# A change to a kernel

A Trainium2 kernel in raw Bass. Each change is traced through the code before it is run; then its result is given, and at the end why.

## The inputs

The reference program's inputs, by name, type and shape:

~~~text
x: float32 [16, 256, 256]
ctx_1024: float32 [16, 77, 256]
g_xattn: float32 [1]
g_ffn: float32 [1]
L0_xattn_ln1_g: float32 [256]
L0_xattn_ln1_b: float32 [256]
L0_xattn_ln2_g: float32 [256]
L0_xattn_ln2_b: float32 [256]
L0_xattn_Wq: float32 [256, 1024]
L0_xattn_Wkv: float32 [256, 2048]
L0_xattn_Wo: float32 [1024, 256]
L0_ffn_router_w: float32 [256, 16]
L0_ffn_router_bias: float32 [16]
L0_ffn_expert_gate_w: float32 [15, 256, 128]
L0_ffn_expert_up_w: float32 [15, 256, 128]
L0_ffn_expert_down_w: float32 [15, 128, 256]
L0_ffn_conv_w: float32 [128, 256, 3]
L0_ffn_shared_up_w: float32 [256, 128]
L0_ffn_shared_down_w: float32 [128, 256]
~~~

## The kernel

This version passes the check below. Parts that the changes do not touch are left out, as marked.

~~~python
from contextlib import ExitStack
from collections import namedtuple
import concourse.bass as bass
from concourse import mybir
F32 = mybir.dt.float32
F32R = mybir.dt.float32r
ACT = mybir.ActivationFunctionType
ALU = mybir.AluOpType
AX = mybir.AxisListType
P = 128
HALF = P // 2
NOWHERE = 1e9
def group(**parts):
    return namedtuple("Group", list(parts))(**parts)
def build(nc, x, ctx_in, g_xattn, g_ffn, ln1_g, ln1_b, ln2_g, ln2_b, Wq, Wkv, Wo,
          router_w, router_bias, gate_w, up_w, down_w, conv_w, sh_up, sh_down, out):
    B, SQ, D = x.shape
    SC = ctx_in.shape[1]
    INNER = Wq.shape[1]
    DH = HALF
    H = INNER // DH
    PAIRS = H // 2
    KD = D // P
    QT = SQ // P
    NT = B * QT
    SKV = SQ + SC
    SKVE = SKV + SKV % 2
    KT = [(i * P, min(P, SKV - i * P)) for i in range((SKV + P - 1) // P)]
    NKT = len(KT)
    EPS = 1e-5
    SCALE = 1.0 / float(DH) ** 0.5
    assert NKT == 3 and KD == 2 and QT == 2
    with ExitStack() as keep:
        X = keep.enter_context(nc.sbuf_tensor("X", [P, NT, D], F32))
        ident = keep.enter_context(nc.sbuf_tensor("ident", [P, P], F32))
        tanh_g = keep.enter_context(nc.sbuf_tensor("tanh_g", [P, 2], F32))
        E = router_w.shape[1]
        TILES = (2 * B * SQ + E * (P - 1)) // P
# ... lines 39 to 50 stand in the diff
            exp.sync(sp, att.sync(sp))
        @block.gpsimd
        def _(pool):
            exp.gpsimd(pool, att.gpsimd(pool))
        @block.scalar
        def _(act):
            exp.scalar(act, att.scalar(act))
        @block.vector
        def _(dve):
            exp.vector(dve, att.vector(dve))
        @block.tensor
        def _(pe):
            exp.tensor(pe, att.tensor(pe))
def routing_state(nc, keep, s):
    B, D, SQ, KD, QT, NT, E = (s[n] for n in "B D SQ KD QT NT E".split())
    U32 = mybir.dt.uint32
    def sb(name, shape, dt=F32):
        return keep.enter_context(nc.sbuf_tensor(name, shape, dt))
    def sem(name):
        return keep.enter_context(nc.semaphore(name))
    I, KS_ = s["sh_up"].shape[1], s["conv_w"].shape[2]
    assert I == P and NT * E == 512
    return group(
        I=I, KS_=KS_,
        w_cv=sb("w_cv", [P, KS_, KD, I]), w_su=sb("w_su", [P, KD, I]), w_sd=sb("w_sd", [P, D]),
        w_rt=sb("w_rt", [P, KD, E]), bias=sb("bias", [P, E]),
        tri=sb("tri", [P, P]), all_ones=sb("all_ones", [P, P]), e_iota=sb("e_iota", [P, E]),
        row_id=sb("row_id", [P, NT]), own_row=sb("own_row", [P, s["TILES"]]),
# ... lines 79 to 92 stand in the diff
    I, KS_ = kept.I, kept.KS_
    PAD = KS_ - 1
    U32 = mybir.dt.uint32
    I32 = mybir.dt.int32
    def sb(name, shape, dt=F32):
        return c.enter_context(nc.sbuf_tensor(name, shape, dt))
    def sem(name):
        return c.enter_context(nc.semaphore(name))
    w_gu = sb("w_gu", [P, NE, KD, 2, I])
    w_dn = sb("w_dn", [P, NE, D])
    yg = sb("yg", [P, 4, 2, D])
    ys = sb("ys", [P, 4, D])
    xT = sb("xT", [P, 2, D])
# ... lines 106 to 116 stand in the diff
    w_top = kept.w_top
    w_id = kept.w_id
# ... lines 119 to 131 stand in the diff
    silu_done = sem("silu_done")
    gated_ready = sem("gated_ready")
    pads_set = sem("pads_set")
    ex_ready = sem("ex_ready")
# ... lines 136 to 138 left out
    shift_ready = sem("shift_ready")
# ... lines 140 to 157 left out
    stored = sem("stored")
    EARLY = 10
    LAST = TILES + 3
# ... lines 161 to 175 stand in the diff
            items += [("reads", n) for n in reads.get(i, ())]
            if i == 7:
                items.append(("weights", slice(WEIGHED, NT)))
        assert att.last_step == N + 19
        shared = EARLY
        loads, sums, stores = ([(4 * b + 20 + n, b) for b in range(B)] for n in (6, 9, 11))
        items.append(("first_tiles", 0))
        for i in range(LAST):
            items.append(("tile", i))
            if i % 8 == 0 and EARLY + i // 8 == shared:
                if i:
                    items.append(("gate", shared - 1))
# ... lines 188 to 194 left out
        for kind, when in (("load", loads), ("sum", sums), ("store", stores)):
            while when:
                items.append((kind, when.pop(0)[1]))
        return items
# ... lines 199 to 201 left out
    def follow(attend, does):
        for kind, i in ORDER:
            if kind == "attend":
                attend(i)
# ... lines 206 to 211 stand in the diff
            sp.dma_start(w_gu[:, :, k, 0, :], gate_w[:, rows, :].rearrange("e p i -> p e i")).then_inc(exp_in, 16)
            sp.dma_start(w_gu[:, :, k, 1, :], up_w[:, rows, :].rearrange("e p i -> p e i")).then_inc(exp_in, 16)
        sp.dma_start(w_dn[:], down_w.rearrange("e i d -> i e d")).then_inc(exp_in, 16)
        def load(i):
            sp.dma_start(xs[:, i % 4], slots_x[i * P:(i + 1) * P, :]).then_inc(xs_in[i % 4], 16)
        def first_tiles(_):
            sp.wait_ge(att.ov_full, att.N)
            sp.wait_ge(att.y_full, att.N)
            sp.wait_ge(route_exp, 4)
            for done in kept.scattered:
                sp.wait_ge(done, 16 * NT)
            for i in range(4):
                load(i)
        def tile(i):
            if i + 4 < TILES:
# ... lines 227 to 229 left out
                load(i + 4)
        results = routed_y[0:2 * NT * P, :].rearrange("(i t p) d -> p t i d", i=2, p=P)
        rows_out = out.rearrange("b (q p) d -> p (b q) d", p=P)
        def load_results(b):
# ... lines 234 to 237 left out
                    sp.wait_ge(final, t - 3)
                sp.dma_start(yg[:, t % 4], results[:, t]).then_inc(yg_in[t % 4], 16)
        def store(b):
# ... lines 241 to 247 stand in the diff
        pool.memset(pool_carrier[:], 0.0).then_inc(pads_set, 1)
        def tile(i):
            if not live(i, 4, TILES)[3]:
# ... lines 251 to 256 left out
            else:
                pool.wait_ge(pads_set, 2)
            pool.tensor_tensor(pool_carrier[:], kept.e_iota[:, 0:1], kept.e_iota[:, 0:1], ALU.add).then_inc(carried, 1)
# ... lines 260 to 297 stand in the diff
                for t in range(QT):
                    n = QT * m + t
# ... lines 300 to 305 stand in the diff
            nc.scalar.activation(ex[:, tiles, :], ex[:, tiles, :], ACT.Exp).then_inc(route_exp, 1)
            nc.scalar.activation(e2[:, tiles], e2[:, tiles], ACT.Exp).then_inc(route_exp, 1)
        def tile(i):
            on = live(i, 4, TILES)
            if on[1]:
# ... lines 311 to 314 left out
                nc.scalar.activation(act_e[:, m % 2, :], pg[m % 2][:, 0:I], ACT.Silu).then_inc(esilu, 1)
            if on[2]:
# ... lines 317 to 320 left out
                nc.scalar.activation(heT[:, m % 2, :], ph, ACT.Copy).then_inc(heT_ready, 1)
            if on[3]:
                m = i - 3
                act.wait_ge(ey_full, m + 1)
# ... lines 325 to 331 stand in the diff
        def then(ins):
# ... lines 333 to 341 stand in the diff
            nc.vector.scalar_tensor_tensor(h_shift[:, tl], kept.h_mv[:, tl, 0], -1.0, kept.h_rstd[:, tl],
# ... lines 343 to 354 stand in the diff
                dve.wait_ge(scaled, m + 1)
                for t in range(QT):
                    n = QT * m + t
                    last = nc.vector.scalar_tensor_tensor(X[:, n, :], pys[:, t * D:(t + 1) * D], tanh_g[:, 1:2],
                                                          X[:, n, :], ALU.mult, ALU.add)
                last.then_inc(shared_added, 1)
        def weights(tl):
# ... lines 362 to 369 stand in the diff
            tt(ex[:, tl, :], kept.logits[:, tl, :], over_e(kept.best[:, tl, 0]), ALU.subtract).then_inc(ex_ready, 1)
            then(ts(w_id[:, tl, :], kept.choice[:, tl, :], float(E - 1), None, ALU.is_equal))
            dve.wait_ge(route_exp, 2 * parts[0])
            then(nc.vector.tensor_reduce(z_sum[:, tl], ex[:, tl, :], AX.X, ALU.add))
            then(nc.vector.scalar_tensor_tensor(den[:, tl], z_sum[:, tl], 1e-6, e2[:, tl], ALU.mult, ALU.add))
            then(ts(den[:, tl], den[:, tl], 1.0, None, ALU.add))
            then(nc.vector.reciprocal(den[:, tl], den[:, tl]))
            then(ts(w_top[:, tl, 0], den[:, tl], tanh_g[:, 1:2], None, ALU.mult))
            then(tt(w_top[:, tl, 1], w_top[:, tl, 0], e2[:, tl], ALU.mult))
            then(tt(w_id[:, tl, :], w_id[:, tl, :], w_top[:, tl, :], ALU.mult))
            tt(w_top[:, tl, :], w_top[:, tl, :], w_id[:, tl, :], ALU.subtract)
# ... lines 381 to 383 left out
            ts(x_mul[:, tl], x_mul[:, tl], 1.0, None, ALU.add).then_inc(mul_ready, 1)
        def tile(i):
            on = live(i, 4, TILES)
# ... lines 387 to 395 left out
            if on[1]:
# ... lines 397 to 400 left out
                tt(he[:, m % 2, :], pg[m % 2][:, I:2 * I], act_e[:, m % 2, :], ALU.mult).then_inc(he_ready, 1)
        def add(t, i):
            return nc.vector.scalar_tensor_tensor(X[:, t, :], yg[:, t % 4, i, :], w_top[:, t, i:i + 1],
                                                  X[:, t, :], ALU.mult, ALU.add)
        def combine(b):
            dve.wait_ge(shared_added, b + 1)
            for t in range(QT * b, QT * (b + 1)):
                dve.wait_ge(yg_in[t % 4], 16 * (t // 4 + 1))
                add(t, 0).then_inc(first_added, 1)
# ... lines 410 to 416 stand in the diff
            pe.wait_ge(free, last // len(att.pj) + 2)
# ... lines 418 to 443 stand in the diff
                pe.wait_ge(gated_ready, m + 1)
                if m:
                    pe.wait_ge(shared_added, m)
                else:
                    pe.wait_ge(att.y_read, B)
                for t in range(QT):
                    last = nc.tensor.matmul(pys[:, t * D:(t + 1) * D], gated[:, m % 2, t * P:(t + 1) * P],
                                            kept.w_sd[:], start=True, stop=True)
                last.then_inc(down_full, 1)
# ... lines 453 to 456 left out
        def first_tiles(_):
            pe.wait_ge(exp_in, 16 * (2 * KD + 1))
            pe.wait_ge(att.exped, 4 * att.N)
            pe.wait_ge(att.pt_lo, 2 * att.N)
            pe.wait_ge(att.pt_hi, att.N)
        def tile(i):
            on = live(i, 4, TILES)
# ... lines 464 to 485 left out
            if on[2]:
# ... lines 487 to 490 left out
                nc.tensor.transpose(ph, he[:, m % 2, :], ident[:]).then_inc(heT_full, 1)
            if on[3]:
                m = i - 3
                e = expert_of(m % 4)
                pe.wait_ge(heT_ready, m + 1)
                if m:
                    pe.wait_ge(ey_ready, m)
# ... lines 498 to 507 stand in the diff
    UNROLL = 2 * PAIRS
    LAG_S, LAG_T, LAG_AV, LAG_Y = 1, 2, 3, 3
    V_STEPS = {0: 0, 1: 1, 2: 2, 4: 3, 5: 4, 6: 5}
# ... lines 511 to 516 left out
    def sb(name, shape, dt=F32):
        return c.enter_context(nc.sbuf_tensor(name, shape, dt))
    def sem(name):
        return c.enter_context(nc.semaphore(name))
    def banks(name, n):
        return [c.enter_context(nc.psum_tensor(f"{name}{i}", [P, 512], F32)) for i in range(n)]
# ... lines 523 to 537 left out
    V = sb("V", [P, NKT, INNER])
# ... lines 539 to 542 left out
    PT = sb("PT", [P, 2, NKT, 2 * SQ])
    OT_hl = sb("OT_hl", [P, 2, 2, SQ], F32R)
# ... lines 545 to 554 left out
    h_turned = sb("h_turned", [P, KD, SQ])
# ... lines 556 to 575 left out
        wo = weights.enter_context(nc.sbuf_tensor("wo", [P, 2, PAIRS, D], F32R))
    pj = banks("pj", 2)
    st = [c.enter_context(nc.psum_tensor(f"st{i}", [P, 2, 512], F32)) for i in range(2)]
    ov = banks("ov", 1)[0]
    yb = banks("yb", 1)[0]
# ... lines 581 to 604 left out
    pj_free = [sem(f"pj_free{i}") for i in range(len(pj))]
# ... lines 606 to 614 left out
    pt_lo = sem("pt_lo")
    pt_hi = sem("pt_hi")
    ov_full = sem("ov_full")
    ot_hi = sem("ot_hi")
    ot_lo = sem("ot_lo")
    y_full = sem("y_full")
    y_read = sem("y_read")
    h_var = sem("h_var")
    h_std = sem("h_std")
# ... lines 624 to 629 stand in the diff
    ranks_read = sem("ranks_read")
    slots_ready = sem("slots_ready")
    second_ready = sem("second_ready")
    pool_steps = sem("pool_steps")
    cv_full = sem("cv_full")
    STATS, VAR, ROWS, TURN, LOGITS, PICK, RANK, PAGES, SLOTS, SECOND = 13, 14, 16, 17, 19, 22, 22, 23, 26, 27
# ... lines 636 to 651 left out
        for kind, i in fills(n):
# ... lines 653 to 656 left out
    def filled(kind, per, bb, off):
        size, a_batch = len(pj), in_loop // 2
        if isinstance(bb, int):
            n = number[kind, per * bb + off]
            return n, pj[n % size], pj_free[n % size], n // size + 1
        n = number[kind, 2 * per + off]
        assert number[kind, 4 * per + off] == n + 2 * a_batch
        return (a_batch * (bb - 2) + n, pj[n % size], pj_free[n % size],
                a_batch // size * (bb - 2) + (n // size + 1))
# ... lines 666 to 681 left out
    def known(v):
        return not isinstance(v, int) or v >= 1
# ... lines 684 to 691 left out
    def phase(bb, u, has, f):
        if (u - f) % PAIRS or not has(f):
            return None
        j = bb + (u - f) // PAIRS
        return j, ((u - f) // PAIRS) % 2
# ... lines 697 to 701 left out
    def route_vector(dve, bb, u, has):
        tt, ts, stt = nc.vector.tensor_tensor, nc.vector.tensor_scalar, nc.vector.scalar_tensor_tensor
# ... lines 704 to 712 left out
        at = phase(bb, u, has, STATS)
# ... lines 714 to 725 left out
        at = phase(bb, u, has, ROWS)
        if at:
# ... lines 728 to 737 left out
            nc.vector.tensor_copy(h_send[:, v, :, D], tiles_of(kept.row_id, j)).then_inc(h_rows, 1)
        at = phase(bb, u, has, PICK)
        if at:
# ... lines 741 to 759 left out
            tt(seen[:, v, 2, :], seen[:, v, 1, :], picks[:, v, 1, :], ALU.add).then_inc(picks_ready, 1)
        at = phase(bb, u, has, PAGES)
# ... lines 762 to 776 left out
        at = phase(bb, u, has, SLOTS)
# ... lines 778 to 790 left out
        at = phase(bb, u, has, SECOND)
# ... lines 792 to 798 left out
        at = phase(bb, u, has, LOGITS)
# ... lines 800 to 805 left out
        at = phase(bb, u, has, RANK)
# ... lines 807 to 811 left out
    def route_columns_free(pe, bb, u, has):
        for k in range(KD):
            at = phase(bb, u, has, TURN + k + 1)
            if at:
                pe.wait_ge(h_read, KD * at[0] + k + 1)
        at = phase(bb, u, has, LOGITS + 1)
        if at:
            pe.wait_ge(route_in[LOGITS], at[0] + 1)
        at = phase(bb, u, has, RANK + 1)
        if at:
            pe.wait_ge(ranks_read, at[0] + 1)
        if isinstance(bb, int) and bb == 0 and 7 <= u < 7 + kept.KS_:
            pe.wait_ge(kept.cv_ready, u - 6)
    def route_pool(pool, bb, u, has):
        at = phase(bb, u, has, VAR)
# ... lines 827 to 834 left out
        for i, f in enumerate((SLOTS, SECOND)):
# ... lines 836 to 842 left out
            for t in range(QT):
                pool.indirect_dma_start(
                    out=slots_x, out_offset=bass.IndirectOffsetOnAxis(ap=slot_i[:, v, t, i:i + 1], axis=0),
                    in_=h_send[:, v, t, :], in_offset=None).then_inc(kept.scattered[i], 16)
    def route_scalar(act, bb, u, has):
        for k in range(KD):
            at = phase(bb, u, has, TURN + k)
# ... lines 850 to 855 stand in the diff
            at = phase(bb, u, has, TURN + k)
            if at:
                j, v = at
                if k == 0:
                    pe.wait_ge(h_rows, j + 1)
                else:
                    pe.wait_ge(h_read, KD * j + k)
                for t in range(QT):
                    last = nc.tensor.transpose(H_COLS[:, t * P:(t + 1) * P], h_send[:, v, t, k * P:(k + 1) * P], ident[:])
                last.then_inc(h_full, 1)
        at = phase(bb, u, has, LOGITS)
        if at:
            j, v = at
            pe.wait_ge(h_read, KD * j + KD)
# ... lines 870 to 874 left out
        at = phase(bb, u, has, RANK)
# ... lines 876 to 884 left out
    def sync(sp):
        sp.dma_start(ctx_t[0:SC, :], ctx_in[0]).then_inc(ctx_loaded, 16)
        rows = x.rearrange("b (q p) d -> p (b q) d", p=P)
        sp.dma_start(X[:, 0:QT, :], rows[:, 0:QT, :]).then_inc(x_in, 16)
# ... lines 889 to 891 left out
        for i in range(KD, 3 * KD):
            k, n = i % KD, i // KD - 1
            sp.dma_start(w_stage[i], Wkv[k * P:(k + 1) * P, n * INNER:(n + 1) * INNER]).then_inc(w_in[i], 16)
        sp.dma_start(X[:, QT:2 * QT, :], rows[:, QT:2 * QT, :]).then_inc(x_second, 16)
# ... lines 896 to 902 left out
        def step(bb, u, has):
            b = bb + u // PAIRS
            if isinstance(bb, int) and bb == 0 and 1 <= u <= 3:
                part = slice(u * B // 4 * QT if u > 1 else 2 * QT, (u + 1) * B // 4 * QT)
                sp.dma_start(X[:, part, :], rows[:, part, :]).then_inc(x_rest, 16)
            if isinstance(bb, int) and bb == 0 and u < TILES // CLEARED:
                sp.dma_start(slots_x[u * CLEARED * P:(u + 1) * CLEARED * P, :].rearrange("(c p) d -> p c d", p=P),
                             zeros[:].unsqueeze(1).to_broadcast([P, CLEARED, D + 2])).then_inc(slots_clear, 16)
            if isinstance(bb, int) and bb == 0 and u == 4:
                sp.wait_ge(wo_split, 2)
                sp.dma_start(conv_raw, conv_w).then_inc(kept.conv_in, 16)
                sp.dma_start(kept.w_su[:], sh_up.rearrange("(k p) i -> p k i", p=P)).then_inc(kept.misc_in, 16)
# ... lines 915 to 920 stand in the diff
                             ).then_inc(ctx_loaded, 16)
        return pipeline(sp, step)
    def gpsimd(pool):
        pool.memset(ident[:], 0.0).then_inc(consts, 1)
# ... lines 925 to 929 left out
        pool.affine_select(out=ident[:], in_=ident[:], compare_op=ALU.not_equal, fill=1.0, base=0,
                           pattern=[[-1, P]], channel_multiplier=1).then_inc(tables, 1)
        pool.memset(zeros[:, 0:D], 0.0).then_inc(zeros_set, 1)
        pool.memset(zeros[:, D:D + 1], NOWHERE).then_inc(zeros_set, 1)
        pool.memset(zeros[:, D + 1:D + 2], 0.0).then_inc(zeros_set, 1)
# ... lines 935 to 942 left out
        def step(bb, u, has):
# ... lines 944 to 948 left out
            if isinstance(bb, int) and bb == 0 and u == 2:
                for i in range(2):
                    pool.wait_ge(wo_hi, i + 1)
                    pool.tensor_tensor(wo[:, 1, wo_half(i), :], wo_stage(i), wo[:, 0, wo_half(i), :].bitcast(F32),
                                       ALU.subtract).then_inc(wo_split, 1)
            if has(LAG_S):
                m, v = PAIRS * bb + u - LAG_S, (u - LAG_S) % 2
                pool.wait_ge(inv_ready, m + 1)
                pool.tensor_tensor(probs[:, v, 0, 0:SKV], probs[:, v, 0, 0:SKV],
                                   inv_sum[:, v, 0:1].to_broadcast([P, SKV]), ALU.mult).then_inc(normed, 1)
                for i in range(1, 2):
                    pool.tensor_scalar(probs[:, v, i, 0:SKV], probs[:, v, i, 0:SKV],
                                       inv_sum[:, v, i:i + 1], None, ALU.mult).then_inc(normed, 1)
# ... lines 962 to 986 left out
    def scalar(act):
        for k in range(KD):
            act.dma_start(w_stage[k], Wq[k * P:(k + 1) * P, :]).then_inc(w_in[k], 16)
        act.dma_start(tanh_g[:, 0:1], g_xattn.partition_broadcast(P)).then_inc(gate_in, 16)
        act.dma_start(tanh_g[:, 1:2], g_ffn.partition_broadcast(P)).then_inc(gate_in, 16)
        hi = [wq[:, 0, k, :] for k in range(KD)] + \
             [wkv[:, 0, k, n * INNER:(n + 1) * INNER] for n in range(2) for k in range(KD)]
        for i, w in enumerate(hi):
            act.wait_ge(w_in[i], 16)
            nc.scalar.activation(w, w_stage[i], ACT.Copy).then_inc(w_hi, 1)
        act.wait_ge(gate_in, 32)
        nc.scalar.activation(tanh_g[:], tanh_g[:], ACT.Tanh).then_inc(gates, 1)
        def step(bb, u, has):
            p, r = u % PAIRS, u % 2
            copy = nc.scalar.activation
            if has(LAG_S):
                m, v = PAIRS * bb + u - LAG_S, (u - LAG_S) % 2
                for i in range(4):
                    act.wait_ge(maxed, 2 * m + i // 2 + 1)
                    nc.scalar.activation(probs[:, v, i, 0:SKV], st_bank(i)[:, 0:SKV], ACT.Exp,
                                         bias=neg_max[:, v, i:i + 1],
                                         accum_out=sums[:, v, i:i + 1]).then_inc(exped, 1)
            if has(0):
                n, bank, _, _ = filled("Q", PAIRS, bb, u)
                act.wait_ge(pj_full, n + 1)
                copy(Q_hl[:, r, 0, :], bank[:, 0:SQ], ACT.Copy, scale=SCALE).then_inc(q_hi, 1)
            if has(LAG_AV):
                m, v = PAIRS * bb + u - LAG_AV, (u - LAG_AV) % 2
                act.wait_ge(ov_full, m + 1)
                if known(m - 1):
                    act.wait_ge(y_full, m - 1)
                copy(OT_hl[:, v, 0, :], ov[:, 0:SQ], ACT.Copy).then_inc(ot_hi, 1)
            if isinstance(bb, int) and bb == 0 and u == 2:
                for i in range(2):
                    act.wait_ge(wo_in[i], 16)
                    copy(wo[:, 0, wo_half(i), :], wo_stage(i), ACT.Copy).then_inc(wo_hi, 1)
            if has(0):
                n, bank, _, _ = filled("K", PAIRS, bb, u)
                act.wait_ge(pj_full, n + 1)
                copy(K_hl[:, r, 0, :], bank[:, 0:SKVE], ACT.Copy).then_inc(k_hi, 1)
            if has(LAG_S):
                m, v = PAIRS * bb + u - LAG_S, (u - LAG_S) % 2
                act.wait_ge(inv_ready, m + 1)
                for i in range(2, 4):
                    copy(probs[:, v, i, 0:SKV], probs[:, v, i, 0:SKV], ACT.Copy,
                         scale=inv_sum[:, v, i:i + 1]).then_inc(normed_too, 1)
            if has(LAG_T):
                m, v = PAIRS * bb + u - LAG_T, (u - LAG_T) % 2
                kn = KT[2][1]
                act.wait_ge(pt_full, NKT * m + 3)
                copy(PT[0:kn, v, 2, :], st_bank(2)[0:kn, :], ACT.Copy).then_inc(pt_hi, 1)
            if p in V_STEPS and has(0):
                kt, half = V_STEPS[p] % NKT, V_STEPS[p] // NKT
                kn = KT[kt][1]
                n, bank, free, _ = filled("V", len(V_STEPS), bb, len(V_STEPS) * (u // PAIRS) + V_STEPS[p])
                act.wait_ge(pj_full, n + 1)
                copy(V[0:kn, kt, half * 512:(half + 1) * 512], bank[0:kn, :], ACT.Copy).then_inc(free, 1)
# ... lines 1044 to 1049 left out
    def vector(dve):
        tt = nc.vector.tensor_tensor
# ... lines 1052 to 1054 left out
        def layer_norm(j, part):
# ... lines 1056 to 1071 left out
            if part == 1:
# ... lines 1073 to 1076 left out
                nc.vector.tensor_scalar(z[0:SC, QT, :], ctx_t[0:SC, :], mv[0:SC, 0, QT, 0:1],
                                        rstd[0:SC, 0, QT:QT + 1], ALU.subtract, ALU.mult).then_inc(ctx_used, 1)
# ... lines 1079 to 1093 left out
        def transposed(bb, j_off, k):
            n, bank, free, _ = filled("L", KD, bb, KD * j_off + k)
# ... lines 1096 to 1098 left out
            nc.vector.tensor_scalar(lT32[:, k, SQ:SKV], bank[:, SQ:SKV], gb[:, 0, k:k + 1],
                                    gb[:, 1, k:k + 1], ALU.mult, ALU.add).then_inc(free, 1)
        def split_rows(bb, j_off, k, v):
            _, _, free, value = filled("L", KD, bb, KD * j_off + k)
# ... lines 1103 to 1105 left out
            tt(lT[:, v, 1, k, :], lT32[:, k, :], lT[:, v, 0, k, :].bitcast(F32), ALU.subtract).then_inc(lt_ready, 1)
        dve.wait_ge(x_in, 16)
        for part in range(2):
            layer_norm(0, part)
        lo = [(wq, k, 0) for k in range(KD)] + [(wkv, k, n) for n in range(2) for k in range(KD)]
        def split_weights(pieces):
            for i in pieces:
                w, k, n = lo[i]
                dve.wait_ge(w_hi, i + 1)
                cols = slice(n * INNER, (n + 1) * INNER)
                tt(w[:, 1, k, cols], w_stage[i], w[:, 0, k, cols].bitcast(F32), ALU.subtract).then_inc(w_lo, 1)
        split_weights(range(1))
        layer_norm(0, 2)
        split_weights(range(1, KD))
        dve.wait_ge(ln_in, 16 * 4)
        for k in range(KD):
            transposed(0, 0, k)
# ... lines 1123 to 1130 stand in the diff
                dve.wait_ge(y_full, PAIRS * (j + 1))
                for t in range(QT):
                    row = X[:, bass.ds(QT * j + t, 1), :].rearrange("p a d -> p (a d)")
                    last = nc.vector.scalar_tensor_tensor(row, yb[:, t * D:(t + 1) * D], tanh_g[:, 0:1], row,
                                                          ALU.mult, ALU.add)
                last.then_inc(y_read, 1)
            if has(LAG_S):
                m, v = PAIRS * bb + u - LAG_S, (u - LAG_S) % 2
                for i in range(2):
                    dve.wait_ge(st_full, 2 * m + i + 1)
                    nc.vector.tensor_reduce(neg_max[:, v, 2 * i:2 * i + 2], st[i][:, :, 0:SKV], AX.X,
# ... lines 1142 to 1144 left out
            if isinstance(bb, int) and bb == 0 and u == 12:
# ... lines 1146 to 1151 left out
                nc.vector.reciprocal(inv_sum[:, v, :], sums[:, v, :]).then_inc(inv_ready, 1)
            if has(0):
                _, bank, free, _ = filled("Q", PAIRS, bb, u)
                dve.wait_ge(q_hi, PAIRS * bb + u + 1)
# ... lines 1156 to 1166 stand in the diff
                tt(K_hl[:, r, 1, :], bank[:, 0:SKVE], K_hl[:, r, 0, :].bitcast(F32), ALU.subtract
                   ).then_inc(free, 1)
            next_rows = p in L_STEPS and exists(b + 1) and exists(b)
            if has(LAG_T):
                m, v = PAIRS * bb + u - LAG_T, (u - LAG_T) % 2
                for kt in range(2):
                    dve.wait_ge(pt_full, NKT * m + kt + 1)
                    nc.vector.tensor_copy(PT[:, v, kt, :], st_bank(kt)).then_inc(pt_lo, 1)
            if next_rows:
                transposed(bb, u // PAIRS + 1, L_STEPS[p])
                split_rows(bb, u // PAIRS + 1, L_STEPS[p], (u // PAIRS + 1) % 2)
# ... lines 1178 to 1183 stand in the diff
            for k in range(KD):
                for i, (a, r) in enumerate(((0, 0), (0, 1), (1, 0))):
                    last = mm(out, lhs(a, k), rhs(r, k), start=(k == 0 and i == 0),
                              stop=(k == KD - 1 and i == 2))
            return last
        def transposes(bb, j_off, k):
            pe.wait_ge(rows_ready, bb + j_off + 1)
            _, bank, free, value = filled("L", KD, bb, KD * j_off + k)
            pe.wait_ge(free, value)
            for t in range(QT):
                nc.tensor.transpose(bank[:, t * P:(t + 1) * P], z[:, t, k * P:(k + 1) * P], ident[:])
            nc.tensor.transpose(bank[:, SQ:SKV], z[0:SC, QT, k * P:(k + 1) * P],
                                ident[0:SC, 0:SC]).then_inc(pj_full, 1)
        def step(bb, u, has):
            b, p, w = bb + u // PAIRS, u % PAIRS, (u // PAIRS) % 2
            first = isinstance(bb, int) and bb == 0 and u == 0
            def turned(kt):
                m, v = PAIRS * bb + u - LAG_T, (u - LAG_T) % 2
                k0, kn = KT[kt]
                if has(LAG_S):
                    pe.wait_ge(exped, 4 * (m + 1) + (kt + 1 if kt < 2 else 4))
                elif kt == 0:
                    pe.wait_ge(pt_lo, 2 * m)
                    pe.wait_ge(pt_hi, m)
                for i in range(4):
                    head, qt = i % 2, i // 2
# ... lines 1210 to 1212 left out
            if has(LAG_S):
                m, r = PAIRS * bb + u - LAG_S, (u - LAG_S) % 2
                _, _, kfree, kvalue = filled("K", PAIRS, bb, u - LAG_S)
                pe.wait_ge(kfree, kvalue + 1)
                if isinstance(m, int) and m == 1:
                    pe.wait_ge(exped, 4 * m)
                if known(m - 1):
                    pe.wait_ge(pt_lo, 2 * (m - 1))
                    pe.wait_ge(pt_hi, m - 1)
                for qt in range(QT):
                    for n, (a, a_) in enumerate(((0, 0), (0, 1), (1, 0))):
                        for head in range(2):
                            own = slice(head * HALF, (head + 1) * HALF)
# ... lines 1226 to 1250 stand in the diff
                if first:
                    pe.wait_ge(w_lo, KD)
                _, bank, free, value = filled("Q", PAIRS, bb, u)
                pe.wait_ge(free, value)
                split3(bank[:, 0:SQ], lambda a, k: wq[:, a, k, p * P:(p + 1) * P],
                       lambda a, k: lT[:, w, a, k, 0:SQ]).then_inc(pj_full, 1)
                if first:
                    pe.wait_ge(w_lo, 2 * KD)
                _, bank, free, value = filled("K", PAIRS, bb, u)
# ... lines 1260 to 1262 left out
            if has(LAG_T):
                pe.wait_ge(normed, 2 * (PAIRS * bb + u - LAG_T + 1))
                pe.wait_ge(normed_too, 2 * (PAIRS * bb + u - LAG_T + 1))
# ... lines 1266 to 1268 left out
            if p in V_STEPS and has(0):
                kt, half = V_STEPS[p] % NKT, V_STEPS[p] // NKT
                k0, kn = KT[kt]
                if first:
                    pe.wait_ge(w_lo, 3 * KD)
                _, bank, free, value = filled("V", len(V_STEPS), bb, len(V_STEPS) * (u // PAIRS) + V_STEPS[p])
                pe.wait_ge(free, value)
                split3(bank[0:kn, :], lambda a, k: lT[:, w, a, k, k0:k0 + kn],
                       lambda a, k: wkv[:, a, k, INNER + half * 512:INNER + (half + 1) * 512]).then_inc(pj_full, 1)
# ... lines 1278 to 1280 left out
            if has(LAG_Y):
                pe.wait_ge(ot_lo, PAIRS * bb + u - LAG_Y + 1)
# ... lines 1283 to 1290 left out
            if isinstance(bb, int) and bb == 0 and u == 15:
                pe.wait_ge(kept.cv_ready, kept.KS_)
# ... lines 1293 to 1295 left out
            if has(LAG_Y):
# ... lines 1297 to 1299 left out
                if isinstance(m, int) and m == 0:
                    pe.wait_ge(wo_split, 2)
                for t in range(QT):
                    for i, (a, r_) in enumerate(((0, 0), (0, 1), (1, 0))):
                        last = mm(yb[:, t * D:(t + 1) * D], OT_hl[:, v, a, t * P:(t + 1) * P], wo[:, r_, q, :],
                                  start=(q == 0 and t == 0 and i == 0), stop=(q == PAIRS - 1 and i == 2),
                                  skip_group_check=True)
                last.then_inc(y_full, 1)
        pe.wait_ge(tables, 1)
        pe.wait_ge(consts, 5)
# ... lines 1310 to 1320 stand in the diff
        ot_lo=ot_lo, h_rows=h_rows, slots_clear=slots_clear)
_INS = ["x", "ctx_1024", "g_xattn", "g_ffn", "L0_xattn_ln1_g", "L0_xattn_ln1_b", "L0_xattn_ln2_g",
        "L0_xattn_ln2_b", "L0_xattn_Wq", "L0_xattn_Wkv", "L0_xattn_Wo", "L0_ffn_router_w",
# ... lines 1324 to 1336 left out
~~~

## The check

Each version is built for the chip and then run in the instruction-level simulator with its race detector on. The run must end, and the outputs must be finite and agree with the reference within bounds. A version can fail by a data race, a semaphore race, a deadlock, NaN or inf, wrong values, a read of memory that it has not written, or a refusal by the build. The simulator fills memory that was never written with NaN and refuses most reads of bytes that still belong to an earlier tile.

## Change 1, to the kernel above

~~~diff
--- before.py
+++ after.py
@@ -39,12 +39,13 @@
         TILES += TILES % 2
         slots_x = nc.dram_tensor("slots_x", (TILES * P, D + 2), F32, kind="Internal").ap()
         routed_y = nc.dram_tensor("routed_y", (2 * B * SQ + TILES * P, D), F32, kind="Internal").ap()
+        h_kept = nc.dram_tensor("h_kept", (B, P, KD, SQ), F32, kind="Internal").ap()
         own = locals()
         kept = routing_state(nc, keep, own)
         att = attention(nc, keep, X, ident, tanh_g, kept, x, ctx_in, g_xattn, g_ffn, ln1_g, ln1_b, ln2_g, ln2_b,
-                        Wq, Wkv, Wo, router_w, router_bias, conv_w, sh_up, sh_down, slots_x, own)
+                        Wq, Wkv, Wo, router_w, router_bias, conv_w, sh_up, sh_down, slots_x, h_kept, own)
         exp = experts(nc, keep, X, ident, tanh_g, kept, att, gate_w, up_w, down_w,
-                      slots_x, routed_y, out, own)
+                      slots_x, routed_y, h_kept, out, own)
         block = keep.enter_context(nc.Block())
         @block.sync
         def _(sp):
@@ -79,14 +80,14 @@
         h_mv=sb("h_mv", [P, NT, 2]), h_rstd=sb("h_rstd", [P, NT]),
         logits=sb("logits", [P, NT, E]), best=sb("best", [P, NT, 2]),
         choice=sb("choice", [P, NT, 2]),
-        hT=sb("hT", [P, 2, KD, KS_ - 1 + SQ]), h_row=sb("h_row", [P, 2, QT, D]),
+        hT=sb("hT", [P, 4, KD, KS_ - 1 + SQ]),
         act_sh=sb("act_sh", [P, 2, SQ]), gated=sb("gated", [P, 2, SQ]),
         goes_to=sb("goes_to", [P, 8], U32), pool_carrier=sb("pool_carrier", [P, 1]),
-        z_sum=sb("z_sum", [P, NT]), e2=sb("e2", [P, NT]), den=sb("den", [P, NT]),
+        ex=sb("ex", [P, NT, E]), z_sum=sb("z_sum", [P, NT]), e2=sb("e2", [P, NT]), den=sb("den", [P, NT]),
         w_top=sb("w_top", [P, NT, 2]), w_id=sb("w_id", [P, NT, 2]), x_mul=sb("x_mul", [P, NT]), x_add=sb("x_add", [P, NT]), h_shift=sb("h_shift", [P, NT]),
         conv_in=sem("conv_in"), misc_in=sem("misc_in"), route_consts=sem("route_consts"), cv_ready=sem("cv_ready"),
         scattered=[sem("scattered_first"), sem("scattered_second")])
-def experts(nc, c, X, ident, tanh_g, kept, att, gate_w, up_w, down_w, slots_x, routed_y, out, s):
+def experts(nc, c, X, ident, tanh_g, kept, att, gate_w, up_w, down_w, slots_x, routed_y, h_kept, out, s):
     B, SQ, D, KD, QT, NT, EPS, E, TILES = (
         s[n] for n in "B SQ D KD QT NT EPS E TILES".split())
     NE = gate_w.shape[0]
@@ -106,11 +107,11 @@
     act_e = sb("act_e", [P, 2, I])
     he = sb("he", [P, 2, I])
     heT = sb("heT", [P, 2, I])
-    ex = sb("ex", [P, NT, E])
+    ex = kept.ex
     xs = att.V[:].rearrange("p a d -> p (a d)")[:, 0:4 * (D + 2)].rearrange("p (a d) -> p a d", d=D + 2)
     goes_to = kept.goes_to
     pool_carrier = kept.pool_carrier
-    h_row, act_sh, gated, hT = kept.h_row, kept.act_sh, kept.gated, kept.hT
+    act_sh, gated, hT = kept.act_sh, kept.gated, kept.hT
     z_sum = kept.z_sum
     e2 = kept.e2
     den = kept.den
@@ -119,13 +120,11 @@
     x_mul = kept.x_mul
     x_add = kept.x_add
     h_shift = kept.h_shift
-    pts, pgs, pys = att.pj[0], att.pj[1], att.yb
+    pgs, pys = att.pj, att.yb
     pt, ph, py = att.st[0][:, 0, 0:D], att.st[1][:, 1, 0:I], att.ov[:, 0:D]
     pg = [att.st[0][:, 1, 0:2 * I], att.st[1][:, 0, 0:2 * I]]
     exp_in = sem("exp_in")
-    h_ready = sem("h_ready")
-    t_full = sem("t_full")
-    hT_ready = sem("hT_ready")
+    hT_in = [sem(f"hT_in{i}") for i in range(4)]
     down_full = sem("down_full")
     shared_added = sem("shared_added")
     gu_full = sem("gu_full")
@@ -161,15 +160,13 @@
     WEIGHED = QT * (B - 2)
     def plan():
         N = att.N
-        before = {0: [N], 1: [N + 1], 2: [N + 2, N + 3]}
         during = {2: [N + 4, N + 5], 3: [N + 6], 4: range(N + 7, N + 11), 5: [N + 11], 6: range(N + 12, N + 15),
                   7: range(N + 15, N + 19), 8: [N + 19]}
         reads = {3: [N + 6], 5: [N + 11], 6: [N + 14]}
-        items = []
-        for i in range(EARLY):
-            items += [("attend", n) for n in before.get(i, ())]
-            if i == 2:
-                items += [("reads", N + 3), ("weights", slice(0, WEIGHED))]
+        items = [("attend", N), ("weights", slice(0, WEIGHED)), ("shared", 0), ("gate", 0),
+                 ("attend", N + 1), ("soon", N + 2), ("shared", 1), ("late", N + 2), ("gate", 1),
+                 ("attend", N + 3), ("reads", N + 3)]
+        for i in range(2, EARLY):
             items.append(("shared", i))
             items += [("attend", n) for n in during.get(i, ())]
             items.append(("gate", i))
@@ -206,6 +203,16 @@
             elif kind in does:
                 does[kind](i)
     def sync(sp, attend):
+        def load_turned(b):
+            sp.wait_ge(att.h_out, 16 * (b + 1))
+            if b >= 4:
+                sp.wait_ge(gu_full, b - 3)
+            sp.dma_start(hT[:, b % 4, :, PAD:PAD + SQ], h_kept[b]).then_inc(hT_in[b % 4], 16)
+        def shared(i):
+            if 4 <= i + 3 < B:
+                load_turned(i + 3)
+        for b in range(4):
+            load_turned(b)
         sp.wait_ge(att.pj_full, att.fills)
         for k in range(KD):
             rows = slice(k * P, (k + 1) * P)
@@ -241,7 +248,8 @@
             for t in range(QT * b, QT * (b + 1)):
                 sp.wait_ge(final, t + 1)
                 sp.dma_start(rows_out[:, t, :], X[:, t, :]).then_inc(stored, 16)
-        follow(attend, {"first_tiles": first_tiles, "tile": tile, "load": load_results, "store": store})
+        follow(attend, {"soon": attend, "shared": shared, "first_tiles": first_tiles, "tile": tile,
+                        "load": load_results, "store": store})
         sp.wait_ge(stored, 16 * NT)
     def gpsimd(pool, attend):
         pool.memset(hT[:].rearrange("p a k t -> p (a k) t")[:, :, 0:PAD], 0.0).then_inc(pads_set, 1)
@@ -260,38 +268,11 @@
             pool.indirect_dma_start(
                 out=routed_y, out_offset=bass.IndirectOffsetOnAxis(ap=goes_to[:, m % 8:m % 8 + 1], axis=0),
                 in_=ys[:, m % 4, :], in_offset=None).then_inc(ys_out[m % 4], 16)
-        follow(attend, {"tile": tile})
+        follow(attend, {"soon": attend, "tile": tile})
     def scalar(act, attend):
         parts = [0]
-        def rows(b):
-            if b >= 2:
-                act.wait_ge(t_full, b - 1)
-            act.wait_ge(shift_ready, 1 if QT * b < WEIGHED else 2)
-            for t in range(QT):
-                n = QT * b + t
-                last = nc.scalar.activation(h_row[:, b % 2, t, :], X[:, n, :], ACT.Identity,
-                                            bias=h_shift[:, n:n + 1], scale=kept.h_rstd[:, n:n + 1])
-            last.then_inc(h_ready, 1)
         def shared(i):
             on = live(i, 3, B)
-            if i == 0:
-                rows(0)
-            if i + 1 < B:
-                rows(i + 1)
-            if on[0]:
-                act.wait_ge(t_full, i + 1)
-                if i == 0:
-                    act.wait_ge(pads_set, 2)
-                if i >= 2:
-                    act.wait_ge(gu_full, i - 1)
-                nc.scalar.activation(hT[:, i % 2, :, PAD:PAD + SQ],
-                                     pts[:].rearrange("p (k t) -> p k t", k=KD), ACT.Copy).then_inc(hT_ready, 1)
-            if on[1]:
-                m = i - 1
-                act.wait_ge(gu_full, m + 1)
-                if m >= 2:
-                    act.wait_ge(gated_ready, m - 1)
-                nc.scalar.activation(act_sh[:, m % 2, :], pgs[:, 0:SQ], ACT.Silu).then_inc(silu_done, 1)
             if on[2]:
                 m = i - 2
                 act.wait_ge(mul_ready, 1 if QT * m < WEIGHED else 2)
@@ -300,6 +281,11 @@
                     last = nc.scalar.activation(X[:, n, :], X[:, n, :], ACT.Identity,
                                                 bias=x_add[:, n:n + 1], scale=x_mul[:, n:n + 1])
                 last.then_inc(scaled, 1)
+            if on[0]:
+                act.wait_ge(gu_full, i + 1)
+                if i >= 2:
+                    act.wait_ge(gated_ready, i - 1)
+                nc.scalar.activation(act_sh[:, i % 2, :], pgs[i % 2][:, 0:SQ], ACT.Silu).then_inc(silu_done, 1)
         def weights(tiles):
             parts[0] += 1
             act.wait_ge(ex_ready, parts[0])
@@ -325,7 +311,7 @@
                 if m >= 4:
                     act.wait_ge(ys_out[m % 4], 16 * (m // 4))
                 nc.scalar.activation(ys[:, m % 4, :], py, ACT.Copy).then_inc(ey_ready, 1)
-        follow(attend, {"shared": shared, "weights": weights, "tile": tile})
+        follow(attend, {"soon": attend, "shared": shared, "weights": weights, "tile": tile})
     def vector(dve, attend):
         tt, ts = nc.vector.tensor_tensor, nc.vector.tensor_scalar
         steps, parts = [0], [0]
@@ -333,9 +319,6 @@
             steps[0] += 1
             ins.then_inc(weigh, 1)
             dve.wait_ge(weigh, steps[0])
-        def shared(i):
-            if i == 0:
-                shift(slice(0, WEIGHED))
         def shift(tl):
             dve.wait_ge(att.h_rows, tl.stop // QT)
             dve.wait_ge(att.y_read, tl.stop // QT)
@@ -343,12 +326,12 @@
                                            ALU.mult, ALU.mult).then_inc(shift_ready, 1)
         def gate(i):
             on = live(i, 3, B)
-            if on[1]:
-                m = i - 1
-                dve.wait_ge(silu_done, m + 1)
-                if m >= 2:
-                    dve.wait_ge(down_full, m - 1)
-                tt(gated[:, m % 2, :], pgs[:, SQ:2 * SQ], act_sh[:, m % 2, :], ALU.mult).then_inc(gated_ready, 1)
+            if on[0]:
+                dve.wait_ge(silu_done, i + 1)
+                if i >= 2:
+                    dve.wait_ge(down_full, i - 1)
+                tt(gated[:, i % 2, :], pgs[i % 2][:, SQ:2 * SQ], act_sh[:, i % 2, :], ALU.mult
+                   ).then_inc(gated_ready, 1)
             if on[2]:
                 m = i - 2
                 dve.wait_ge(down_full, m + 1)
@@ -362,8 +345,7 @@
             parts[0] += 1
             n = tl.stop - tl.start
             dve.wait_ge(att.h_rows, tl.stop // QT)
-            if tl.start:
-                shift(tl)
+            shift(tl)
             def over_e(v):
                 return v.unsqueeze(2).to_broadcast([P, n, E])
             tt(e2[:, tl], kept.best[:, tl, 1], kept.best[:, tl, 0], ALU.subtract)
@@ -410,7 +392,8 @@
             for t in range(QT * b, QT * (b + 1)):
                 dve.wait_ge(first_added, t + 1)
                 add(t, 1).then_inc(final, 1)
-        follow(attend, {"shared": shared, "gate": gate, "weights": weights, "reads": lambda n: att.vector_reads(dve, n), "tile": tile, "sum": combine})
+        follow(attend, {"soon": attend, "gate": gate, "weights": weights,
+                        "reads": lambda n: att.vector_reads(dve, n), "tile": tile, "sum": combine})
     def tensor(pe, attend):
         for i, free in enumerate(att.pj_free):
             last = max(n for n in range(att.fills) if n % len(att.pj) == i)
@@ -418,26 +401,18 @@
         def shared(i):
             on = live(i, 3, B)
             if on[0]:
-                pe.wait_ge(h_ready, i + 1)
-                if i:
-                    pe.wait_ge(hT_ready, i)
-                for t in range(QT):
-                    for k in range(KD):
-                        last = nc.tensor.transpose(pts[:, k * SQ + t * P:k * SQ + (t + 1) * P],
-                                                   h_row[:, i % 2, t, k * P:(k + 1) * P], ident[:])
-                last.then_inc(t_full, 1)
-            if on[1]:
-                m = i - 1
-                pe.wait_ge(hT_ready, m + 1)
-                if m:
-                    pe.wait_ge(gated_ready, m)
+                pe.wait_ge(hT_in[i % 4], 16 * (i // 4 + 1))
+                if i == 0:
+                    pe.wait_ge(pads_set, 2)
+                if i >= 2:
+                    pe.wait_ge(gated_ready, i - 1)
                 taps = [(k, j) for k in range(KD) for j in range(KS_)]
                 for n, (k, j) in enumerate(taps):
-                    nc.tensor.matmul(pgs[:, 0:SQ], kept.w_cv[:, j, k, :], hT[:, m % 2, k, j:j + SQ],
+                    nc.tensor.matmul(pgs[i % 2][:, 0:SQ], kept.w_cv[:, j, k, :], hT[:, i % 4, k, j:j + SQ],
                                      start=(n == 0), stop=(n == len(taps) - 1))
                 for k in range(KD):
-                    last = nc.tensor.matmul(pgs[:, SQ:2 * SQ], kept.w_su[:, k, :], hT[:, m % 2, k, PAD:PAD + SQ],
-                                            start=(k == 0), stop=(k == KD - 1))
+                    last = nc.tensor.matmul(pgs[i % 2][:, SQ:2 * SQ], kept.w_su[:, k, :],
+                                            hT[:, i % 4, k, PAD:PAD + SQ], start=(k == 0), stop=(k == KD - 1))
                 last.then_inc(gu_full, 1)
             if on[2]:
                 m = i - 2
@@ -498,10 +473,11 @@
                 nc.tensor.matmul(py, heT[:, m % 2, :],
                                  w_dn[:, bass.ds(e, 1), :].rearrange("p a d -> p (a d)"),
                                  start=True, stop=True).then_inc(ey_full, 1)
-        follow(attend, {"shared": shared, "first_tiles": first_tiles, "tile": tile})
+        follow(attend, {"soon": lambda n: att.tensor_ahead(pe, n), "late": attend, "shared": shared,
+                        "first_tiles": first_tiles, "tile": tile})
     return group(sync=sync, gpsimd=gpsimd, scalar=scalar, vector=vector, tensor=tensor)
 def attention(nc, c, X, ident, tanh_g, kept, x, ctx_in, g_xattn, g_ffn, ln1_g, ln1_b, ln2_g, ln2_b,
-              Wq, Wkv, Wo, router_w, router_bias, conv_w, sh_up, sh_down, slots_x, s):
+              Wq, Wkv, Wo, router_w, router_bias, conv_w, sh_up, sh_down, slots_x, h_kept, s):
     B, SQ, D, SC, INNER, DH, H, PAIRS, KD, QT, SKV, SKVE, KT, NKT, EPS, SCALE, NT, E, TILES = (
         s[n] for n in "B SQ D SC INNER DH H PAIRS KD QT SKV SKVE KT NKT EPS SCALE NT E TILES".split())
     N = B * PAIRS
@@ -624,6 +600,7 @@
     h_rows = sem("h_rows")
     h_full = sem("h_full")
     h_read = sem("h_read")
+    h_out = sem("h_out")
     logits_full = sem("logits_full")
     picks_ready = sem("picks_ready")
     rank_full = sem("rank_full")
@@ -850,6 +827,8 @@
             if at:
                 j, v = at
                 act.wait_ge(h_full, KD * j + k + 1)
+                if k == 0 and known(j):
+                    act.wait_ge(h_out, 16 * j)
                 nc.scalar.activation(h_turned[:, k, :], H_COLS, ACT.Copy).then_inc(h_read, 1)
     def route_tensor(pe, bb, u, has):
         for k in range(KD):
@@ -915,6 +894,11 @@
                 sp.dma_start(kept.w_sd[:], sh_down).then_inc(kept.misc_in, 16)
                 sp.dma_start(kept.w_rt[:], router_w.rearrange("(k p) e -> p k e", p=P)).then_inc(kept.misc_in, 16)
                 sp.dma_start(kept.bias[:], router_bias.partition_broadcast(P)).then_inc(kept.misc_in, 16)
+            at = phase(bb, u, has, TURN + 2)
+            if at:
+                j, v = at
+                sp.wait_ge(h_read, KD * j + KD)
+                sp.dma_start(h_kept[bass.ds(j, 1)].rearrange("a p k t -> p (a k) t"), h_turned[:]).then_inc(h_out, 16)
             if u % PAIRS == 6 and exists(b + 2):
                 sp.wait_ge(ctx_used, b + 2)
                 sp.dma_start(ctx_t[0:SC, :], ctx_in[bass.ds(b + 2, 1)].rearrange("a s d -> (a s) d")
@@ -1123,8 +1107,14 @@
             split_rows(0, 0, k, 0)
         split_weights(range(KD, 3 * KD))
         dve.wait_ge(gates, 1)
+        def low_outputs(bb, u):
+            m, v = PAIRS * bb + u - LAG_AV, (u - LAG_AV) % 2
+            dve.wait_ge(ot_hi, m + 1)
+            tt(OT_hl[:, v, 1, :], ov[:, 0:SQ], OT_hl[:, v, 0, :].bitcast(F32), ALU.subtract).then_inc(ot_lo, 1)
         def step(bb, u, has):
             b, p, r = bb + u // PAIRS, u % PAIRS, u % 2
+            if has(LAG_AV) and not has(LAG_T):
+                low_outputs(bb, u)
             done = PAIRS - 1 + LAG_Y
             if (u - done - 1) % PAIRS == 0 and has(LAG_Y + 1):
                 j = bb + (u - done - 1) // PAIRS
@@ -1156,11 +1146,8 @@
                 nc.vector.scalar_tensor_tensor(Q_hl[:, r, 1, :], bank[:, 0:SQ], SCALE,
                                                Q_hl[:, r, 0, :].bitcast(F32), ALU.mult, ALU.subtract
                                                ).then_inc(free, 1)
-            if has(LAG_AV):
-                m, v = PAIRS * bb + u - LAG_AV, (u - LAG_AV) % 2
-                dve.wait_ge(ot_hi, m + 1)
-                tt(OT_hl[:, v, 1, :], ov[:, 0:SQ], OT_hl[:, v, 0, :].bitcast(F32), ALU.subtract
-                   ).then_inc(ot_lo, 1)
+            if has(LAG_AV) and has(LAG_T):
+                low_outputs(bb, u)
             if has(0):
                 _, bank, free, _ = filled("K", PAIRS, bb, u)
                 dve.wait_ge(k_hi, PAIRS * bb + u + 1)
@@ -1178,6 +1165,25 @@
             if has(0):
                 route_vector_reads(dve, bb, u, has)
         return pipeline(dve, step)
+    def head_outputs(pe, bb, u, has):
+        m, v, q = PAIRS * bb + u - LAG_AV, (u - LAG_AV) % 2, (u - LAG_AV) % PAIRS
+        if known(m):
+            pe.wait_ge(ot_lo, m)
+        route_columns_free(pe, bb, u, has)
+        part = q // (PAIRS // 2)
+        if q % (PAIRS // 2) == 0:
+            last_v = len(V_STEPS) * ((u - LAG_AV) // PAIRS) + NKT * part + NKT - 1
+            _, _, vfree, vvalue = filled("V", len(V_STEPS), bb, last_v)
+            pe.wait_ge(vfree, vvalue + 1)
+        pe.wait_ge(pt_lo, 2 * m + 2)
+        pe.wait_ge(pt_hi, m + 1)
+        for kt in range(NKT):
+            kn = KT[kt][1]
+            for half in range(2):
+                head = 2 * q + half
+                last = nc.tensor.matmul(ov[half * HALF:(half + 1) * HALF, 0:SQ], V[0:kn, kt, head * DH:(head + 1) * DH],
+                          PT[0:kn, v, kt, half * SQ:(half + 1) * SQ], start=(kt == 0), stop=(kt == NKT - 1))
+        last.then_inc(ov_full, 1)
     def tensor(pe):
         mm = nc.tensor.matmul
         def split3(out, lhs, rhs):
@@ -1226,25 +1232,8 @@
                             last = mm(st_bank(2 * qt + head)[:, 0:SKVE], Q_hl[own, r, a, qt * P:(qt + 1) * P],
                                       K_hl[own, r, a_, :], start=(n == 0), stop=(n == 2))
                     last.then_inc(st_full, 1)
-            if has(LAG_AV):
-                m, v, q = PAIRS * bb + u - LAG_AV, (u - LAG_AV) % 2, (u - LAG_AV) % PAIRS
-                if known(m):
-                    pe.wait_ge(ot_lo, m)
-                route_columns_free(pe, bb, u, has)
-                part = q // (PAIRS // 2)
-                if q % (PAIRS // 2) == 0:
-                    last_v = len(V_STEPS) * ((u - LAG_AV) // PAIRS) + NKT * part + NKT - 1
-                    _, _, vfree, vvalue = filled("V", len(V_STEPS), bb, last_v)
-                    pe.wait_ge(vfree, vvalue + 1)
-                pe.wait_ge(pt_lo, 2 * m + 2)
-                pe.wait_ge(pt_hi, m + 1)
-                for kt in range(NKT):
-                    kn = KT[kt][1]
-                    for half in range(2):
-                        head = 2 * q + half
-                        last = mm(ov[half * HALF:(half + 1) * HALF, 0:SQ], V[0:kn, kt, head * DH:(head + 1) * DH],
-                                  PT[0:kn, v, kt, half * SQ:(half + 1) * SQ], start=(kt == 0), stop=(kt == NKT - 1))
-                last.then_inc(ov_full, 1)
+            if has(LAG_AV) and not (isinstance(bb, int) and PAIRS * bb + u == N + 2):
+                head_outputs(pe, bb, u, has)
             if has(0):
                 if p == 0:
                     pe.wait_ge(lt_ready, KD * (b + 1))
@@ -1310,11 +1299,15 @@
         for k in range(KD):
             transposes(0, 0, k)
         return pipeline(pe, step)
+    def tensor_ahead(pe, n):
+        bb = n // UNROLL * 2
+        head_outputs(pe, bb, n - PAIRS * bb, lambda lag: 0 <= n - lag < N)
     def vector_reads(dve, n):
         bb = n // UNROLL * 2
         route_vector_reads(dve, bb, n - PAIRS * bb, lambda lag: 0 <= n - lag < N)
     return group(
         sync=sync, gpsimd=gpsimd, scalar=scalar, vector=vector, tensor=tensor, vector_reads=vector_reads,
+        tensor_ahead=tensor_ahead, h_out=h_out,
         V=V, pj=pj, st=st, ov=ov, yb=yb, N=N, fills=total,
         last_step=PAIRS * (B - 1) + SECOND, pj_free=pj_free,
         pj_full=pj_full, ov_full=ov_full, y_full=y_full, y_read=y_read, exped=exped, pt_lo=pt_lo, pt_hi=pt_hi,
~~~

### Trace

1. The diff in order.
 - `h_kept` is a new DRAM tensor (B, P, KD, SQ).
 - kept: `hT` goes from 2 to 4 slots, `h_row` goes away, and `ex` moves in from `experts`.
 - `pgs` becomes both `pj` banks. `hT_in[4]` and `h_out` are added; `h_ready`, `t_full` and `hT_ready` are removed.
 - `plan` puts weights before shared 0 and splits step N+2 into "soon" and "late".
 - sync gains `load_turned` and an `h_turned` store at TURN+2.
 - scalar loses `rows` and the `hT` copy, and does silu at on[0]. Vector gates at on[0], and `shift` is always inside `weights`.
 - PE loses its transposes and reads `hT[:, i % 4]`.
 - attention: scalar waits `h_out`, `low_outputs` can run first in a step, and `head_outputs` and `tensor_ahead` are split out.

2. Sizes. INNER = 1024 gives PAIRS = 8. `last_step == N + 19` agrees with 8(B-1)+27. NT*E = 512 fits B = 16, NT = 32, E = 16, so N = 128. With small KS_, `hT` grows by about 4.03 KiB, `h_row` gives back 4 KiB and `ex` adds 2 KiB to kept. The total cannot be formed from the printed lines.

3. `h_turned` store. Scalar writes `h_turned[:, k, :]` at steps 8j+17 and 8j+18, each with `.then_inc(h_read, 1)`. sync at 8j+19 waits `h_read >= 2j+2`, so both halves are written. Can scalar overwrite the buffer during the DMA? For k == 0 and j >= 1 it waits `h_out >= 16*j`, the full count of stores 0..j-1. For k == 1 it follows that wait on the same queue. PE's logits read precedes PE's next transposes, which `h_full` reports; matmuls complete in program order. No hole.

4. `h_out` as a semaphore. This store's 16 increments come from separate engines, and the Trainium skill's DMA page warns that two DMAs in flight on one semaphore can fill each other's counts. Store j+1 needs `h_read` of j+1, which sits behind scalar's wait for `16*(j+1)`. One store is in flight at a time, so 16(b+1) in `load_turned(b)` is exact.

5. Loop deadlock? Scalar at 8j+17 needs sync step 8j+11, which needs scalar step 8j+10. sync's other wait, `ctx_used >= b+2` at 8b+6, concerns a layer norm that precedes the blocked scalar step. The chain runs strictly backwards.

6. Store shape. `h_kept[bass.ds(j,1)].rearrange("a p k t -> p (a k) t")` gives [P, 2, 256], as `h_turned[:]` has. Dim a has size 1, but its stride is not k's extent. Whether rearrange merges it is builder behaviour; mathematically the merged dim is just k. The SBUF side steps partitions in dim 0 only. The residual risk is small.

7. Loads into `hT`. b = 0..3 need `h_out` up to 64, long reached. b = 4 at shared 1 waits `gu_full >= 1`, and slot 0 was read by gu(0). b = 9 at shared 6 waits 6: gu(5) used the same slot 1. b = 15 at shared 12 waits 12, gu(11), slot 3, and `h_out` 256. Store 15 is at step 139 = N+11, attended in `during[5]`, before shared 12. Store 14 is at N+3, before shared 11. sync never waits on a store that it issues later. PE waits `hT_in[i % 4] >= 16*(i//4+1)`; load b is issued only after gu(b-4), which had waited for the slot's previous count. The pads are other bytes, and PE waits `pads_set >= 2` at i == 0.

8. Contents. Old `pts[k*SQ + t*P]` held transposed normalised rows; `H_COLS[t*P]` per k has the same layout. `h_send`'s arithmetic is in left-out lines, so equality with X*rstd+shift is not fully visible; it is the router's and experts' input.

9. Banks. gu(i) writes `pgs[i % 2]` and for i >= 2 waits `gated_ready >= i-1`, so gate(i-2) has read it after silu(i-2). gu(0) and gu(1) rest on the `pj_free` waits at the top of `tensor`, which cover both banks before attend N. Within a bank the conv group closes before the second start clears bits, and data stay. Silu and gate on one bank are ordered by `silu_done`, so there is no ACT/DVE collision. The removed waits on `t_full` and `hT_ready` go with the removed transposes and copies; before the conv matmuls, which stay, the wait on `hT_in` takes the place of the one on `hT_ready`.

10. `gated` and `act_sh`. gate(i) waits `down_full >= i-1`, down(i-2) of the same slot. PE's shared(i) issues gu(i) before down(i-2), so silu(i) and gate(i) do not depend on anything behind them. down(i-2) needs `shared_added >= i-2`, from gate(i-1). At i = 2 it needs `y_read >= 16`, given in attend N+3, earlier on vector. At i = 17 only down(15) and its add remain.

11. Early weights cover tiles 0..27, batches 0..13. Batch 13: rows at step 120, logits at 123, pick at 126, y_read at 115; all are below N. `ex` could have overlapped attention weights while in `experts`; in kept it has its own bytes. scalar has weights right after attend N, so `route_exp >= 2` comes. Is `h_shift` ready? `shift` now stands where the second call already had it. Scaling X for m = 14, 15 needs `mul_ready` 2, after `y_read >= 16`; m <= 13 needs 1, after `h_rows >= 14`.

12. The N+2 split, n = 130, bb = 16, u = 2. PE's `tensor_ahead` does head outputs m = 127: `ot_lo >= 127` and `pt_lo >= 256` come from vector's N+1, `pt_hi >= 128` from scalar's N+1, and `h_read >= 29` from scalar's N+1. Then gu(1), then late. The skip `PAIRS * bb + u == N + 2` prevents a second run.

13. Circle? Scalar's soon N+2 copies `ov` to `OT_hl`, then must wait for `h_full` 30, which PE gives in late N+2. PE's shared(1) needs only `hT_in[1]`. Late N+2 needs `ot_lo >= 128`: vector's `low_outputs` runs first at n = 130, since has(2) is false (128 < 128 fails), and needs only `ot_hi`. Silu(1) and gate(1) then follow. No cycle.

14. PE's H transposes in late N+2 against reads of `ov`: line 1282's `ot_lo` wait stands in has(LAG_Y), but the exact place of `route_tensor` is left out. Its order after head outputs is unchanged, and only gu(1) on another bank comes between. At N+1 low outputs stay mid-step as before; at small n, has(3) implies has(2), so nothing moves.

15. Names: `tensor_ahead` and `h_out` are exported, `h_kept` is passed to both functions, and "soon" is in all five `does`. "late" is only in PE's, where it calls the full step.

16. Weighing. The riskiest new access is the single-buffered `h_turned` store, closed by `act.wait_ge(h_out, 16 * j)`; next comes `hT` slot reuse, closed by `sp.wait_ge(gu_full, b - 3)`. What stays open is the size-1 merge, SBUF room and unseen lines, none of which shows a fault. The version is expected to pass.

Verdict before the run: it passes the check (chance of passing: 86 in 100).

### Result

The version passed the check. It also gave the right result on a Trainium2 chip.

## Why change 1 passed

A near version read memory that it had not written, or went out of bounds:

~~~text
RuntimeError: Attempt to read data for sbuf tensor wo (id: 84) accessed memory that's potentially conflicting with
  - ex (line 99, 
~~~

From that version to this one:

~~~diff
--- before.py
+++ after.py
@@ -84,5 +84,5 @@
         act_sh=sb("act_sh", [P, 2, SQ]), gated=sb("gated", [P, 2, SQ]),
         goes_to=sb("goes_to", [P, 8], U32), pool_carrier=sb("pool_carrier", [P, 1]),
-        z_sum=sb("z_sum", [P, NT]), e2=sb("e2", [P, NT]), den=sb("den", [P, NT]),
+        ex=sb("ex", [P, NT, E]), z_sum=sb("z_sum", [P, NT]), e2=sb("e2", [P, NT]), den=sb("den", [P, NT]),
         w_top=sb("w_top", [P, NT, 2]), w_id=sb("w_id", [P, NT, 2]), x_mul=sb("x_mul", [P, NT]), x_add=sb("x_add", [P, NT]), h_shift=sb("h_shift", [P, NT]),
         conv_in=sem("conv_in"), misc_in=sem("misc_in"), route_consts=sem("route_consts"), cv_ready=sem("cv_ready"),
@@ -108,5 +108,5 @@
     he = sb("he", [P, 2, I])
     heT = sb("heT", [P, 2, I])
-    ex = sb("ex", [P, NT, E])
+    ex = kept.ex
     xs = att.V[:].rearrange("p a d -> p (a d)")[:, 0:4 * (D + 2)].rearrange("p (a d) -> p a d", d=D + 2)
     goes_to = kept.goes_to
~~~

The change moves `("weights", slice(0, WEIGHED))` from after `("attend", N + 3)` to directly after `("attend", N)`. With N = 128 and LAG_Y = 3, PE still has the `yb` matmuls for m = 126 and 127 to issue in steps N+1 and N+2, and each reads `wo[:, r_, q, :]`. Vector's `tt(ex[:, tl, :], ...)` now has no wait behind those reads.

`wo` is entered on the inner stack `weights`, and the message shows that its bytes are given again to tensors of `experts`. In the near version `ex = sb("ex", [P, NT, E])` in `experts` took some of them. The simulator refused a read of `wo` as conflicting with `ex`; the reader is likely such a `yb` matmul. `ex=sb("ex", [P, NT, E])` in `routing_state` together with `ex = kept.ex` is entered on `keep` before attention and stays held, so the early write meets no attention bytes.

The kernel before the change also had `ex` in `experts`. There vector's step N+3 stood first, with `dve.wait_ge(y_full, PAIRS * (j + 1))`, which is 128 for j = 15, so every `wo` read was complete. The deciding rule, that a tensor on reused bytes may be written only after the old owner's last read of what those bytes hold, comes from the message and the code.

The trace in hindsight. The forecast was right. Step 11 decided it: `ex` "could have overlapped attention weights while in `experts`; in kept it has its own bytes". It did not name `wo`, m = 126 and 127, or the old `y_full` wait of 128, and step 16 ranked two other accesses as riskier.

Step 10 is false in "At i = 17 only down(15) and its add remain": scalar's `shared(17)` also scales X for m = 15. The other step, byte and semaphore counts recount correctly.

Steps 2, 6, 8 and 14 left points to unseen lines or the builder: SBUF room, the size-1 merge, the contents of `h_send` and the place of `route_tensor`. The pass settles for the checker that it builds and that the values agree; the chip run also gave the right result.

To carry over. When a write is moved ahead of the tail of an earlier phase, find out which stack its buffer is allocated on and whether its bytes were released by a tensor that the tail still reads. Look for the wait that used to stand between them.
